# A change to a kernel

A Trainium2 kernel in Tile for eight cores. Each change is traced through the code before it is run; then its result is given, and at the end why.

## The reference

~~~python
import numpy as np
import jax
import jax.numpy as jnp
def _softmax(x, axis=-1):
    return jax.nn.softmax(x, axis=axis)
def _gelu(x):
    return jax.nn.gelu(x, approximate=True)
def _silu(x):
    return jax.nn.silu(x)
def _sigmoid(x):
    return jax.nn.sigmoid(x)
def _layernorm(x, axis=-1, eps=1e-05):
    m = jnp.mean(x, axis=axis, keepdims=True)
    v = jnp.var(x, axis=axis, keepdims=True)
    return (x - m) / jnp.sqrt(v + eps)
def _scatter_add(tgt, idx, src, axis=0):
    return tgt.at[idx].add(src)
def _segment_sum(src, seg, n):
    return jax.ops.segment_sum(src, seg, n)
kernel_name = 'mk_prb_d1_jaxref_r8_5e7d71'
def setup_float32(seed: int=0):
    np.random.seed(seed)
    _w = jnp.asarray
    def _L0_attn_setup():
        import jax, jax.numpy as jnp
        import numpy as np
        key = jax.random.key(0)
        ks = jax.random.split(key, 5)
        B, S, D = (1, 512, 256)
        H, Dh = (16, 128)
        scale = 1.0 / np.sqrt(D).astype(np.float32)
        return {'x': jax.random.normal(ks[0], (B, S, D), dtype=jnp.float32), 'W_K': jax.random.normal(ks[1], (H, Dh, D), dtype=jnp.float32) * scale, 'W_Q': jax.random.normal(ks[2], (H, Dh, D), dtype=jnp.float32) * scale, 'W_V': jax.random.normal(ks[3], (H, Dh, D), dtype=jnp.float32) * scale, 'W_O': jax.random.normal(ks[4], (D, H * Dh), dtype=jnp.float32) * scale}
    _L0_attn_in = _L0_attn_setup()
    def _L0_ffn_setup():
        import jax, jax.numpy as jnp
        import numpy as np
        B, S, D, H = (4, 256, 256, 1024)
        def fwht(x):
            orig_shape = x.shape
            n = orig_shape[-1]
            x = x.reshape(-1, n)
            h = 1
            while h < n:
                xb = x.reshape(-1, n // (2 * h), 2, h)
                a = xb[:, :, 0, :]
                b = xb[:, :, 1, :]
                x = jnp.stack([a + b, a - b], axis=2).reshape(-1, n)
                h *= 2
            scale = jnp.asarray(1.0 / np.sqrt(n), dtype=x.dtype)
            return (x * scale).reshape(orig_shape)
        key = jax.random.key(0)
        kx, k1, k2, k3 = jax.random.split(key, 4)
        x = jax.random.normal(kx, (B, S, D), dtype=jnp.float32)
        W1 = jax.random.normal(k1, (H, D), dtype=jnp.float32) * (1.0 / np.sqrt(D))
        W2 = jax.random.normal(k2, (D, H), dtype=jnp.float32) * (1.0 / np.sqrt(H))
        W3 = jax.random.normal(k3, (H, D), dtype=jnp.float32) * (1.0 / np.sqrt(D))
        return {'x': x, 'W1': W1, 'W2': W2, 'W3': W3}
    _L0_ffn_in = _L0_ffn_setup()
    _d = {'L0_attn_x': _L0_attn_in['x'], 'L0_attn_W_K': _L0_attn_in['W_K'], 'L0_attn_W_Q': _L0_attn_in['W_Q'], 'L0_attn_W_V': _L0_attn_in['W_V'], 'L0_attn_W_O': _L0_attn_in['W_O'], 'L0_ffn_W1': _L0_ffn_in['W1'], 'L0_ffn_W2': _L0_ffn_in['W2'], 'L0_ffn_W3': _L0_ffn_in['W3']}
    _x0 = _d['L0_attn_x']
    _d['L0_attn_x'] = jax.random.normal(jax.random.fold_in(jax.random.key(0), 1), (1, 2048, 256), dtype=_x0.dtype)
    del _x0
    return _d
def reference_float32(L0_attn_x, L0_attn_W_K, L0_attn_W_Q, L0_attn_W_V, L0_attn_W_O, L0_ffn_W1, L0_ffn_W2, L0_ffn_W3):
    def _L0_attn_ref(x, W_K, W_Q, W_V, W_O):
        import jax, jax.numpy as jnp
        import numpy as np
        b, pos, d_model = x.shape
        d_head = W_K.shape[1]
        k = jnp.einsum('ihd,bpd->biph', W_K, x)
        q = jnp.einsum('ihd,bpd->biph', W_Q, x)
        v = jnp.einsum('ihd,bpd->biph', W_V, x)
        scores = jnp.einsum('biph,biqh->biqp', k, q)
        mask = jnp.tril(jnp.ones((pos, pos), dtype=x.dtype))
        masked = scores * mask - jnp.float32(10000000000.0) * (1.0 - mask)
        attn = jax.nn.softmax(masked / jnp.sqrt(jnp.float32(d_head)), axis=-1)
        z = jnp.einsum('biqp,biph->biqh', attn, v)
        z_flat = jnp.transpose(z, (0, 2, 1, 3)).reshape(b, pos, -1)
        out = jnp.einsum('df,bqf->bqd', W_O, z_flat)
        return out
    def _L0_ffn_ref(x, W1, W2, W3):
        import jax, jax.numpy as jnp
        import numpy as np
        B, S, D, H = (4, 256, 256, 1024)
        def fwht(x):
            orig_shape = x.shape
            n = orig_shape[-1]
            x = x.reshape(-1, n)
            h = 1
            while h < n:
                xb = x.reshape(-1, n // (2 * h), 2, h)
                a = xb[:, :, 0, :]
                b = xb[:, :, 1, :]
                x = jnp.stack([a + b, a - b], axis=2).reshape(-1, n)
                h *= 2
            scale = jnp.asarray(1.0 / np.sqrt(n), dtype=x.dtype)
            return (x * scale).reshape(orig_shape)
        up_gate = jnp.einsum('bsd,hd->bsh', x, W1)
        up_lin = jnp.einsum('bsd,hd->bsh', x, W3)
        hidden = jax.nn.silu(up_gate) * up_lin
        hidden = fwht(hidden)
        out = jnp.einsum('bsh,dh->bsd', hidden, W2)
        return out
    x = L0_attn_x
    xn = _layernorm(x, axis=-1)
    x = x + _L0_attn_ref(xn, L0_attn_W_K, L0_attn_W_Q, L0_attn_W_V, L0_attn_W_O) + _L0_ffn_ref(xn, L0_ffn_W1, L0_ffn_W2, L0_ffn_W3)
    return x
_drawn_inputs = setup_float32
def setup_float32(seed=0):
    import zlib
    import numpy as np
    out = dict(_drawn_inputs(seed))
    spreads = {}
    factors = {}
    for name, (base, spread) in spreads.items():
        noise = np.random.default_rng([zlib.crc32(name.encode()), seed]).standard_normal(out[name].shape)
        drawn = base * np.exp(spread * noise) if base else spread * noise
        out[name] = jnp.asarray(drawn.astype(out[name].dtype))
    for name, factor in factors.items():
        out[name] = (out[name] * factor).astype(out[name].dtype)
    return out
def setup_inputs():
    return {k: jnp.asarray(v).astype(jnp.bfloat16) for k, v in setup_float32(0).items()}
def reference(**inputs):
    out = reference_float32(**{k: v.astype(jnp.float32) for k, v in inputs.items()})
    return jax.tree.map(lambda v: v.astype(jnp.bfloat16), out)
~~~

## The kernel

This version passes the check below.

~~~python
import numpy as np
import ml_dtypes
import concourse.bass as bass
from concourse import mybir
from concourse.masks import make_identity
_ALL = ("core_a", "core_b", "hbm")
def input_shard_spec():
    return {
        "L0_attn_W_K": (_ALL, None, None),
        "L0_attn_W_Q": (_ALL, None, None),
        "L0_attn_W_V": (_ALL, None, None),
        "L0_attn_W_O": (None, _ALL),
        "L0_ffn_W1": (_ALL, None),
        "L0_ffn_W3": (_ALL, None),
    }
ACT = mybir.ActivationFunctionType
OP = mybir.AluOpType
AX = mybir.AxisListType
BF = mybir.dt.bfloat16
F32 = mybir.dt.float32
GROUPS = [list(range(8))]
NCH = 4
LOOK = 3
RL_MIN, RL_MAX = 1e-18, 1e18
PE, DVE, ACTE, POOL, SP = "PE", "DVE", "ACT", "POOL", "SP"
class _Plan:
    DELAY = {PE: 200, ACTE: 125, DVE: 150, POOL: 130, SP: 0, "IN": 0}
    TICK, PHASE, NEED = 3413.3, 1570.0, 3060
    def __init__(self, slots, filler, fill_until):
        self.ops, self.writers, self.users, self.slot_of = [], {}, {}, {}
        self.slots, self.filler, self.fill_until = slots, filler, fill_until
    def add(self, eng, dur, prio, fn, r=(), w=(), alloc=None, extra=0):
        opts = eng if isinstance(eng, dict) else {eng: dur}
        i = len(self.ops)
        deps = set()
        for name in r:
            deps.update(self.writers[name])
        for name in w:
            deps.update(self.writers.get(name, ()))
            self.writers.setdefault(name, []).append(i)
        for name in set(r) | set(w):
            self.users.setdefault(name, []).append(i)
        self.ops.append((opts, prio, fn, deps, alloc, extra))
        return i
    def run(self):
        n = len(self.ops)
        end, on = [None] * n, [None] * n
        free = {}
        held = {tag: [None] * k for tag, k in self.slots.items()}
        left = set(range(n))
        order = []
        cols = {}
        def tick(t):
            return int((t - self.PHASE) // self.TICK)
        def rate(t):
            k = tick(t)
            if cols.get(k - 1, 0) < self.NEED:
                return 1.2
            return 1.95 if cols.get(k - 2, 0) >= self.NEED else 2.4
        def slot_times(tags, eng):
            for tag in tags:
                for k, name in enumerate(held[tag]):
                    t = 0
                    if name is not None:
                        us = self.users[name]
                        if any(end[u] is None for u in us):
                            continue
                        t = max(end[u] + (self.DELAY[on[u]] if on[u] != eng else 0) for u in us)
                    yield t, tag, k
        while left:
            cand = {}
            for i in left:
                opts, prio, fn, deps, alloc, extra = self.ops[i]
                if any(end[d] is None for d in deps):
                    continue
                best = None
                for eng, dur in opts.items():
                    t = free.get(eng, 0)
                    for d in deps:
                        lat = self.ops[d][5] + (self.DELAY[on[d]] if on[d] != eng else (110 if eng != PE else 0))
                        t = max(t, end[d] + lat)
                    if alloc:
                        st = min(slot_times(alloc[0], eng), default=None)
                        if st is None:
                            continue
                        t = max(t, st[0])
                    if best is None or t + dur < best[0]:
                        best = (t + dur, t, eng)
                if best:
                    cand.setdefault(best[2], []).append((best[1], prio, i))
            assert cand, "no op can start"
            pick = None
            for eng, c in cand.items():
                t0 = min(c)[0]
                b = min((x for x in c if x[0] <= t0 + (30 if eng == PE else 80)), key=lambda x: (x[1], x[0]))
                if pick is None or b[0] < pick[0][0]:
                    pick = (b, eng)
            (t, _, i), eng = pick
            opts, prio, fn, deps, alloc, extra = self.ops[i]
            dur = opts[eng]
            if eng == PE:
                at = free.get(PE, 0)
                while t < self.fill_until and t - at > 150 + 128 / rate(at):
                    room = min(slot_times(self.filler[0], PE), default=None)
                    if room is None or room[0] > at:
                        break
                    order.append((at, -1, (room[1], room[2]), PE))
                    cols[tick(at)] = cols.get(tick(at), 0) + 128
                    at += 128 / rate(at) + 3
                cols[tick(t)] = cols.get(tick(t), 0) + dur
                dur = dur / rate(t)
            if alloc:
                st = min(slot_times(alloc[0], eng))
                held[st[1]][st[2]] = alloc[1]
                self.slot_of[alloc[1]] = (st[1], st[2])
            free[eng] = end[i] = t + dur
            on[i] = eng
            left.remove(i)
            order.append((t, i, None, eng))
        order.sort(key=lambda o: (o[0], o[1]))
        self.order = [(t, i, eng, (end[i] - t) if i >= 0 else 0) for t, i, s, eng in order]
        out = []
        for t, i, s, eng in order:
            if i < 0:
                out.append(lambda s=s: self.filler[1](s))
            elif len(self.ops[i][0]) > 1:
                out.append(lambda f=self.ops[i][2], eng=eng: f(eng))
            else:
                out.append(self.ops[i][2])
        return out, max(end)
def _hadamard(n):
    h = np.ones((1, 1), np.float32)
    while h.shape[0] < n:
        h = np.block([[h, h], [h, -h]])
    return h
def kernel(tc, ins, outs):
    nc = tc.nc
    x, out = ins["L0_attn_x"], outs[0]
    x_t = x.rearrange("b (n p) d -> p (b n) d", p=128)
    out_t = out.rearrange("b (n p) d -> p (b n) d", p=128)
    scale = float(1.0 / np.sqrt(128.0))
    had = nc.inline_tensor((_hadamard(128) / 64.0).astype(ml_dtypes.bfloat16))
    signs = nc.inline_tensor(
        np.array([[(-1.0) ** (r >> 2 & 1), (-1.0) ** (r >> 1 & 1), (-1.0) ** (r & 1)] for r in range(8)], np.float32)
    )
    with (
        tc.sbuf_pool(name="const", bufs=1) as cp,
        tc.psum_pool(name="ps", bufs=1) as pp,
    ):
        xt = cp.tile([128, 4, 256], BF, name="xt")
        xo = cp.tile([128, 2, 256], BF, name="xo")
        wqk = cp.tile([128, 2, 2, 256], BF, name="wqk")
        wv = cp.tile([128, 2, 256], BF, name="wv")
        w13 = cp.tile([128, 2, 256], BF, name="w13")
        wo = cp.tile([128, 2, 256], BF, name="wo")
        w2 = cp.tile([128, 2, 1024], BF, name="w2")
        hadt = cp.tile([128, 128], BF, name="hadt")
        sg = cp.tile([128, 3], F32, name="sg")
        nc.sync.dma_start(out=xt[:, 0:2], in_=x_t[:, 0:2])
        nc.scalar.dma_start(out=xt[:, 2:4], in_=x_t[:, 2:4])
        nc.sync.dma_start(out=wqk[:, 0], in_=ins["L0_attn_W_K"].rearrange("h k d -> k h d"))
        nc.scalar.dma_start(out=wqk[:, 1], in_=ins["L0_attn_W_Q"].rearrange("h k d -> k h d"))
        nc.scalar.dma_start(out=wv[:], in_=ins["L0_attn_W_V"].rearrange("h k d -> k h d"))
        pid = nc.sync.partition_id()
        x_r = x.rearrange("b (c r p) d -> (b c) r p d", c=4, p=64)
        for c, lo, sl in ((1, 0, 0), (2, 64, 0), (3, 0, 1)):
            nc.sync.dma_start(
                out=xo[lo : lo + 64, sl], in_=x_r[c, bass.ds(pid, 1)].rearrange("r p d -> (r p) d")
            )
        nc.sync.dma_start(out=w13[:, 0], in_=ins["L0_ffn_W1"][:, :])
        nc.sync.dma_start(out=w13[:, 1], in_=ins["L0_ffn_W3"][:, :])
        nc.sync.dma_start(out=sg[:], in_=signs[bass.ds(pid, 1), :].broadcast_to([128, 3]))
        nc.sync.dma_start(out=w2[:], in_=ins["L0_ffn_W2"].rearrange("(a p) f -> p a f", p=128))
        nc.sync.dma_start(out=wo[:], in_=ins["L0_attn_W_O"].rearrange("(a p) f -> p a f", p=128))
        nc.sync.dma_start(out=hadt[:], in_=had[:, :])
        pieces = [(2 * j, 2) for j in range(7)] + [(14, 1), (15, 1)]
        rx = {}
        for t0, n in pieces:
            f = n * 32
            e = 256 // f
            rx[t0] = cp.tile([128, 9, f], BF, name=f"rx{t0}")
            xv = x.rearrange("b (t p) (e k) -> p (b t) e k", p=128, e=e)
            nc.sync.dma_start(
                out=rx[t0][:, 8:9, :],
                in_=xv[:, bass.ds(pid // e + t0, 1), bass.ds(pid % e, 1), :].rearrange("p t e k -> p (t e) k"),
            )
        ident = cp.tile([128, 128], BF, name="ident")
        make_identity(nc, ident[:])
        mask = cp.tile([128, 128], BF, name="mask")
        nc.gpsimd.memset(mask[:], 1.0)
        nc.gpsimd.affine_select(
            out=mask[:], in_=mask[:], compare_op=OP.is_ge, fill=0.0, base=0, pattern=[[1, 128]], channel_multiplier=-1
        )
        vaug = cp.tile([128, 16, 2, 129], BF, name="vaug")
        nc.gpsimd.memset(vaug[:, :, :, 128:129], 1.0)
        warm = cp.tile([128, 512], BF, name="warm")
        nc.vector.memset(warm[:], 0.0)
        xn0 = cp.tile([128, 4, 256], BF, name="xn0")
        xno = cp.tile([128, 2, 256], BF, name="xno")
        xs = cp.tile([128, 3, 2, 64], BF, name="xs")
        xnt0 = cp.tile([128, 2, 512], BF, name="xnt0")
        xnt = [None] + [cp.tile([128, 2, 512], BF, name=f"xnt{c}") for c in range(1, NCH)]
        def xT(c, a, t0, n):
            return (xnt[c] if c else xnt0)[:, a, t0 : t0 + n]
        kq = [cp.tile([128, 2, 2048], BF, name=f"kq{h}") for h in range(2)]
        ht = cp.tile([128, 2048], BF, name="ht")
        wT = [cp.tile([128, 2, 2, 128], BF, name=f"wT{i}") for i in range(2)]
        wvT = cp.tile([128, 2, 2, 128], BF, name="wvT")
        w13T = cp.tile([128, 2, 2, 128], BF, name="w13T")
        woT = cp.tile([128, 2, 256], BF, name="woT")
        w2t1 = cp.tile([128, 2, 512], F32, name="w2t1")
        w2t2 = cp.tile([128, 2, 256], F32, name="w2t2")
        w2c = cp.tile([128, 2, 128], BF, name="w2c")
        w2cT = cp.tile([128, 256], BF, name="w2cT")
        w2p = cp.tile([128, 256], BF, name="w2p")
        part = {t0: cp.tile([128, n, 256], BF, name=f"part{t0}") for t0, n in pieces}
        base15 = cp.tile([128, 256], F32, name="base15")
        z_n = [[cp.tile([128, 128], BF, name=f"zn{h}_{t}") for t in range(16)] for h in range(2)]
        rl = cp.tile([128, 16, 2], F32, name="rl")
        stats = [cp.tile([128, 6], F32, name=f"stats{t}") for t in range(6)]
        mv0 = [cp.tile([128, 2, 2], F32, name=f"mv0{c}") for c in range(3)]
        rstd0 = [cp.tile([128, 2], F32, name=f"rstd0{c}") for c in range(3)]
        epst = cp.tile([128, 1], F32, name="epst")
        dum = cp.tile([128, 2], F32, name="dum")
        nc.gpsimd.memset(epst[:], 1e-5)
        NSLOT = {"s": 3, "z": 3, "p": 2, "pt": 6, "zt": 2, "th": 2, "gg": 2}
        SLOT = {}
        for tag in ("s", "z", "p"):
            for k in range(NSLOT[tag]):
                SLOT[tag, k] = pp.tile([128, 512], F32, name=f"{tag}{k}")
        for tag, dt in (("pt", BF), ("zt", BF), ("th", F32), ("gg", F32)):
            for k in range(NSLOT[tag]):
                SLOT[tag, k] = cp.tile([128, 512], dt, name=f"{tag}{k}")
        ANY = ("p", "s", "z")
        def filler(s):
            nc.tensor.matmul(SLOT[s][:, 0:128], warm[:, 0:128], warm[:, 0:128], start=True, stop=True)
        P = _Plan(NSLOT, (ANY, filler), 24000)
        def T(name):
            return SLOT[P.slot_of[name]]
        def Tb(name):
            return T(name)[:].bitcast(BF)
        def src(name, t):
            P.add("IN", 0, 0, lambda: None, w=[name], extra=t)
        def act(n):
            return 51 + int(n * 0.833)
        def dve(n, bf=False):
            return 66 + int(n * (0.52 if bf else 1.04))
        def copy(n, prio, dst, get, r, w, bf=False, only=None):
            def go(eng):
                (nc.scalar.copy if eng == ACTE else nc.vector.tensor_copy)(dst() if callable(dst) else dst, get())
            opts = {ACTE: act(n), DVE: dve(n, bf)}
            if only:
                P.add(only, opts[only], prio, lambda: go(only), r=r, w=w)
            else:
                P.add(opts, 0, prio, go, r=r, w=w)
        for name, t in [
            ("x0", 2400), ("x1", 2900), ("wk", 3300), ("wq", 3700), ("wv", 4100), ("xo", 5000), ("w13", 5800),
            ("sg", 6200), ("w2", 7900), ("wo", 8200), ("had", 8500), ("rx", 10500),
            ("const", 2000), ("warm", 600),
        ]:
            src(name, t)
        P.add(ACTE, 1400, -100, lambda: nc.scalar.activation(dum[:, 0:1], warm[:, 0:1], ACT.Sqrt), r=["warm"], w=["sq"])
        def ln(g):
            src_t, dst_t = (xt, xn0) if g < 2 else (xo, xno)
            rows = [(2 * g + k, 2 * (g % 2) + k, 64 if g == 2 and k == 1 else 128) for k in range(2)]
            if g == 2:
                nc.gpsimd.memset(mv0[2][:], 1.0)
            for i, k, m in rows:
                P.add(
                    DVE, 335, -90 + i, lambda i=i, k=k, m=m: nc.vector.bn_stats(stats[i][0:m], src_t[0:m, k]),
                    r=[("x0", "x1", "xo")[g]], w=[f"st{i}"],
                )
            for i, k, m in rows:
                P.add(
                    DVE, 75, -90 + i,
                    lambda i=i, m=m: nc.vector.bn_aggr(mv0[g][0:m, i % 2], stats[i][0:m]), r=[f"st{i}"], w=[f"mv{i}"],
                )
            P.add(
                ACTE, 188, -100 + g,
                lambda: nc.scalar.activation(rstd0[g][:], mv0[g][:, :, 1], ACT.Sqrt, bias=epst[:]),
                r=[f"mv{2 * g}", f"mv{2 * g + 1}", "sq"], w=[f"sd{g}"],
            )
            P.add(DVE, 81, -100 + g, lambda: nc.vector.reciprocal(rstd0[g][:], rstd0[g][:]), r=[f"sd{g}"], w=[f"rs{g}"])
            for i, k, m in rows:
                P.add(
                    DVE, 256, -100 + g,
                    lambda i=i, k=k, m=m: nc.vector.tensor_scalar(
                        dst_t[0:m, k], src_t[0:m, k], mv0[g][0:m, i % 2, 0:1], rstd0[g][0:m, i % 2 : i % 2 + 1],
                        op0=OP.subtract, op1=OP.mult,
                    ),
                    r=[f"rs{g}", f"mv{i}"], w=[f"xn{i}"],
                )
        def xtrans(g):
            def tr():
                p = Tb(f"tp0{g}")
                for k in range(2):
                    for a in range(2):
                        nc.tensor.transpose(
                            p[:, a * 256 + k * 128 : a * 256 + (k + 1) * 128],
                            xn0[:, 2 * g + k, a * 128 : (a + 1) * 128],
                            ident[:],
                        )
            P.add(PE, 512, -100 + g, tr, r=[f"xn{2 * g}", f"xn{2 * g + 1}", "const"], w=[f"tp0{g}"], alloc=(ANY, f"tp0{g}"))
            copy(
                512, -100 + g, xnt0[:, :, g * 256 : (g + 1) * 256],
                lambda: Tb(f"tp0{g}")[:, 0:512].rearrange("p (a t) -> p a t", a=2), [f"tp0{g}"], [f"xnt0{g}"], bf=True,
            )
        def own_trans():
            def tr():
                p = Tb("tpo")[:, 0:384].rearrange("p (c a t) -> p a c t", c=3, a=2)
                for a in range(2):
                    sl = slice(a * 128, (a + 1) * 128)
                    nc.tensor.transpose(p[:, a, 0:2], xno[:, 0, sl], ident[:])
                    nc.tensor.transpose(p[:, a, 2], xno[0:64, 1, sl], ident[0:64, 0:64])
            P.add(PE, 384, -98, tr, r=["xn4", "xn5", "const"], w=["tpo"], alloc=(ANY, "tpo"))
            copy(384, -98, xs[:].rearrange("p c a t -> p (c a t)"), lambda: Tb("tpo")[:, 0:384], ["tpo"], ["xs"], bf=True)
        def gather():
            cm = tc.collective(replica_groups=GROUPS, shared_outs=[xnt[c][:] for c in range(1, NCH)], sems=3)
            P.add(POOL, 50, -99, lambda: CC.setdefault("x", cm.__enter__()), w=["enx"], extra=1000)
            def ag(c):
                cc = CC["x"]
                inc = sum(
                    cc.remote_dma_broadcast_einops(
                        xnt[c][:, a].rearrange("p (r t) -> p r t", r=8), xs[:, c - 1, a],
                        remote_sem=cc.sems[c - 1], repeat="R p t -> S p R t",
                    )
                    for a in range(2)
                )
                cc.wait_inc(cc.sems[c - 1], inc, acquire=[xnt[c][:]])
                if c == 3:
                    cm.__exit__(None, None, None)
            for c in range(1, NCH):
                P.add(
                    POOL, 80, -98, lambda c=c: ag(c), r=["enx", "xs"] + ([f"xnt{c - 1}0"] if c > 1 else []),
                    w=[f"xnt{c}0", f"xnt{c}1"], extra=1700 if c == 1 else 600,
                )
        CC = {}
        for g in range(3):
            ln(g)
        for g in range(2):
            xtrans(g)
        own_trans()
        gather()
        def wtrans(name, blocks, srcs, prio, n, dst, out_name, only=None, tags=ANY):
            def tr():
                p = Tb(name)
                for b, ap in blocks:
                    nc.tensor.transpose(p[:, b * 128 : (b + 1) * 128], ap, ident[:])
            P.add(PE, 128 * len(blocks), prio, tr, r=srcs + ["const"], w=[name], alloc=(tags, name))
            copy(n, prio, dst, lambda: Tb(name)[:, 0:n], [name], [out_name], bf=True, only=only)
        for w, nm in enumerate(("wk", "wq")):
            wtrans(
                f"{nm}p", [(h * 2 + a, wqk[:, w, h, a * 128 : (a + 1) * 128]) for h in range(2) for a in range(2)],
                [nm], -95 + w, 512, wT[w][:].rearrange("p h a k -> p (h a k)"), f"{nm}T", only=ACTE,
            )
        P.add(
            ACTE, 1380, -79, lambda: nc.scalar.activation(dum[:, 1:2], warm[:, 0:1], ACT.Exp),
            r=["sd0", "sd1", "sd2"], w=["ex"],
        )
        wtrans(
            "wvp", [(a * 2 + h, wv[:, h, a * 128 : (a + 1) * 128]) for h in range(2) for a in range(2)],
            ["wv"], -58, 512, wvT[:].rearrange("p a h k -> p (a h k)"), "wvT",
        )
        wtrans(
            "w13p", [(w * 2 + a, w13[:, w, a * 128 : (a + 1) * 128]) for w in range(2) for a in range(2)],
            ["w13"], -30, 512, w13T[:].rearrange("p w a k -> p (w a k)"), "w13T",
        )
        def proj_kq0(g, h, prio):
            nm = f"kq0{g}{h}"
            def go():
                p = T(nm)
                for w in range(2):
                    for a in range(2):
                        nc.tensor.matmul(
                            p[:, w * 256 : (w + 1) * 256], wT[w][:, h, a], xT(0, a, g * 256, 256),
                            start=(a == 0), stop=(a == 1),
                        )
            P.add(PE, 1024, prio, go, r=["wkT", "wqT", f"xnt0{g}"], w=[nm], alloc=(ANY, nm))
            copy(
                512, prio, kq[h][:, :, g * 256 : (g + 1) * 256], lambda: T(nm)[:].rearrange("p (w t) -> p w t", w=2),
                [nm], [f"k{h}_{g}", f"q{h}_{g}"],
            )
        def proj_kq(c, w, h, prio):
            nm = f"{'kq'[w]}{h}c{c}"
            def go():
                p = T(nm)
                for a in range(2):
                    nc.tensor.matmul(p[:], wT[w][:, h, a], xT(c, a, 0, 512), start=(a == 0), stop=(a == 1))
            P.add(PE, 1024, prio, go, r=[("wkT", "wqT")[w], f"xnt{c}0"], w=[nm], alloc=(("p",), nm))
            copy(
                512, prio, kq[h][:, w, c * 512 : (c + 1) * 512], lambda: T(nm)[:], [nm], [f"{'kq'[w]}{h}_{2 * c}", f"{'kq'[w]}{h}_{2 * c + 1}"]
            )
        def proj_v(c, j, prio):
            nm = f"v{c}_{j}"
            def go():
                p = T(nm + "p")
                for i in range(2):
                    t = 2 * j + i
                    for a in range(2):
                        nc.tensor.matmul(
                            p[:, i * 256 : (i + 1) * 256],
                            xT(c, a, t * 128, 128),
                            wvT[:, a].rearrange("p h k -> p (h k)"),
                            start=(a == 0),
                            stop=(a == 1),
                        )
            P.add(
                PE, 1024, prio, go, r=["wvT", f"xnt{c}{j}"], w=[nm + "p"], alloc=(ANY if c == 0 else ("p",), nm + "p")
            )
            t0 = 4 * c + 2 * j
            copy(
                512, prio, vaug[:, t0 : t0 + 2, :, 0:128],
                lambda: T(nm + "p")[:].rearrange("p (t h k) -> p t h k", t=2, h=2), [nm + "p"], [nm],
            )
        def ffn_up(c, prio):
            def up(w):
                def go():
                    p = T(f"f{w}_{c}")
                    for a in range(2):
                        nc.tensor.matmul(p[:], w13T[:, w, a], xT(c, a, 0, 512), start=(a == 0), stop=(a == 1))
                P.add(
                    PE, 1024, prio, go, r=["w13T", f"xnt{c}0", f"xnt{c}1"], w=[f"f{w}_{c}"],
                    alloc=(ANY if c == 0 else ("p",), f"f{w}_{c}"),
                )
            up(0)
            up(1)
            P.add(
                ACTE, 478, prio, lambda: nc.scalar.activation(T(f"th{c}")[:], T(f"f0_{c}")[:], ACT.Tanh, scale=0.5),
                r=[f"f0_{c}", "ex"], w=[f"th{c}"], alloc=(("th",), f"th{c}"),
            )
            P.add(
                DVE, 602, prio,
                lambda: nc.vector.scalar_tensor_tensor(
                    T(f"gg{c}")[:], T(f"th{c}")[:], 1.0, T(f"f0_{c}")[:], op0=OP.add, op1=OP.mult
                ),
                r=[f"th{c}", f"f0_{c}"], w=[f"gg{c}"], alloc=(("gg",), f"gg{c}"),
            )
            P.add(
                DVE, 602, prio, lambda: nc.vector.tensor_tensor(ht[:, c * 512 : (c + 1) * 512], T(f"gg{c}")[:], T(f"f1_{c}")[:], op=OP.mult),
                r=[f"gg{c}", f"f1_{c}"], w=[f"ht{c}"],
            )
        def weights2(prio):
            def stt(dur, dst, hi, s, lo, r, w):
                P.add(
                    DVE, dur, prio,
                    lambda: nc.vector.scalar_tensor_tensor(dst, hi, sg[:, s : s + 1], lo, op0=OP.mult, op1=OP.add),
                    r=r, w=w,
                )
            stt(1196, w2t1[:], w2[:, :, 512:1024], 0, w2[:, :, 0:512], ["w2", "sg"], ["w2t1"])
            stt(663, w2t2[:], w2t1[:, :, 256:512], 1, w2t1[:, :, 0:256], ["w2t1"], ["w2t2"])
            stt(396, w2c[:], w2t2[:, :, 128:256], 2, w2t2[:, :, 0:128], ["w2t2"], ["w2c"])
            wtrans(
                "wop", [(h * 2 + a, wo[:, a, h * 128 : (h + 1) * 128]) for h in range(2) for a in range(2)],
                ["wo"], prio, 512, woT[:].rearrange("p h d -> p (h d)"), "woT", tags=("p",),
            )
            wtrans("w2pp", [(a, w2c[:, a]) for a in range(2)], ["w2c"], prio, 256, w2cT[:], "w2cT", tags=("p",))
            P.add(
                PE, 256, prio + 1,
                lambda: nc.tensor.matmul(T("w2pq")[:, 0:256], hadt[:], w2cT[:], start=True, stop=True),
                r=["w2cT", "had"], w=["w2pq"], alloc=(("p",), "w2pq"),
            )
            copy(256, prio + 1, w2p[:], lambda: T("w2pq")[:, 0:256], ["w2pq"], ["w2p"])
        steps = []
        for j in range(7):
            for h in range(2):
                steps.append((h, [(2 * j, 2 * j, 2, 0), (2 * j + 1, 2 * j + 1, 1, 256)]))
                for u in range(j):
                    steps.append((h, [(2 * u, 2 * j, 2, 0), (2 * u + 1, 2 * j, 2, 256)]))
        for t in (14, 15):
            for h in range(2):
                ks = list(range(t, -1, -1))
                while ks:
                    n = 4 if len(ks) > 4 or h == 0 or t == 14 else (len(ks) + 1) // 2
                    steps.append((h, [(k, t, 1, 128 * i) for i, k in enumerate(ks[:n])]))
                    ks = ks[n:]
        total, done = {}, {}
        for h, blocks in steps:
            for k, q, nq, off in blocks:
                for i in range(nq):
                    total[h, q + i] = total.get((h, q + i), 0) + 1
        def attention(i):
            h, blocks = steps[i]
            n = max(off + 128 * nq for k, q, nq, off in blocks)
            def s_mm():
                sp = T(f"s{i}")
                for k, q, nq, off in blocks:
                    nc.tensor.matmul(
                        sp[:, off : off + 128 * nq],
                        kq[h][:, 0, k * 128 : (k + 1) * 128],
                        kq[h][:, 1, q * 128 : (q + nq) * 128],
                        start=True,
                        stop=True,
                    )
            P.add(
                PE, n, i - LOOK, s_mm,
                r=list({f"k{h}_{k // 2}" for k, _, _, _ in blocks} | {f"q{h}_{q // 2}" for _, q, _, _ in blocks}),
                w=[f"s{i}"], alloc=(("s",), f"s{i}"),
            )
            P.add(
                ACTE, act(n), i - LOOK,
                lambda: nc.scalar.activation(T(f"pt{i}")[:, 0:n], T(f"s{i}")[:, 0:n], ACT.Exp, scale=scale),
                r=[f"s{i}", "ex"], w=[f"pt{i}"], alloc=(("pt",), f"pt{i}"),
            )
            dg = [off // 128 for k, q, nq, off in blocks if k == q]
            if dg:
                def msk():
                    d = T(f"pt{i}")[:].rearrange("p (b q) -> p b q", b=4)[:, dg[0] : dg[-1] + 1 : 2, :]
                    nc.vector.tensor_tensor(d, d, mask[:].unsqueeze(1).broadcast_to([128, len(dg), 128]), op=OP.mult)
                P.add(DVE, 202 if len(dg) == 2 else 130, i - LOOK, msk, r=[f"pt{i}", "const"], w=[f"pt{i}"])
            for t in sorted({q + a for _, q, nq, _ in blocks for a in range(nq)}):
                pv = [(k, off + 128 * (t - q)) for k, q, nq, off in blocks if q <= t < q + nq]
                first = (h, t) not in done
                done[h, t] = done.get((h, t), 0) + len(pv)
                last = done[h, t] == total[h, t]
                nm = f"z{h}_{t}"
                def go(pv=pv, first=first, last=last, nm=nm):
                    for b, (k, off) in enumerate(pv):
                        nc.tensor.matmul(
                            T(nm)[:, 0:129],
                            T(f"pt{i}")[:, off : off + 128],
                            vaug[:, k, h],
                            start=(first and b == 0),
                            stop=(last and b == len(pv) - 1),
                        )
                P.add(
                    PE, 129 * len(pv), i, go, r=[f"pt{i}"] + [f"v{k // 4}_{k // 2 % 2}" for k, _ in pv], w=[nm],
                    alloc=(("z",), nm) if first else None,
                )
                if last:
                    zdone(h, t, nm, i)
        def zdone(h, t, nm, prio):
            P.add(
                DVE, 71, prio, lambda: nc.vector.reciprocal(rl[:, t, h : h + 1], T(nm)[:, 128:129]), r=[nm], w=[f"rl{h}{t}"]
            )
            if (h, t) == (1, 15):
                copy(128, prio, z_n[h][t][:], lambda: T(nm)[:, 0:128], [nm], [f"zn{h}{t}"], only=ACTE)
                return
            def norm(eng):
                if eng == ACTE:
                    nc.scalar.activation(z_n[h][t][:], T(nm)[:, 0:128], ACT.Copy, scale=rl[:, t, h : h + 1])
                else:
                    nc.vector.tensor_scalar(z_n[h][t][:], T(nm)[:, 0:128], rl[:, t, h : h + 1], None, op0=OP.mult)
            P.add({DVE: 258, ACTE: 251}, 0, prio, norm, r=[nm, f"rl{h}{t}"], w=[f"zn{h}{t}"])
        def zt_block(nm, blocks, prio, only=None):
            def tr():
                for b, (h, t) in enumerate(blocks):
                    nc.tensor.transpose(Tb(nm + "p")[:, b * 128 : (b + 1) * 128], z_n[h][t][:], ident[:])
            n = 128 * len(blocks)
            P.add(PE, n, prio, tr, r=[f"zn{h}{t}" for h, t in blocks], w=[nm + "p"], alloc=(("p",), nm + "p"))
            def ev(eng):
                (nc.scalar.copy if eng == ACTE else nc.vector.tensor_copy)(T(nm)[:, 0:n], Tb(nm + "p")[:, 0:n])
            opts = {ACTE: act(n), DVE: dve(n, True)}
            if only:
                opts = {only: opts[only]}
            P.add(
                opts, 0, prio, ev if len(opts) > 1 else (lambda: ev(only)), r=[nm + "p"], w=[nm], alloc=(("zt",), nm)
            )
        def out_piece(t0, n, prio):
            c = t0 // 4
            zt = f"zt{t0}"
            zt_block(zt, [(h, t0 + q) for h in range(2) for q in range(n)], prio)
            def go():
                for q in range(n):
                    o = T(f"po{t0}")[:, q * 256 : (q + 1) * 256]
                    t = t0 + q
                    nc.tensor.matmul(o, ht[:, t * 128 : (t + 1) * 128], w2p[:], start=True, stop=False)
                    for h in range(2):
                        b = h * n + q
                        nc.tensor.matmul(o, T(zt)[:, b * 128 : (b + 1) * 128], woT[:, h], start=False, stop=(h == 1))
            P.add(PE, 768 * n, prio, go, r=[zt, f"ht{c}", "w2p", "woT"], w=[f"po{t0}"], alloc=(("p",), f"po{t0}"))
            copy(
                256 * n, prio, part[t0][:].rearrange("p q d -> p (q d)"), lambda: T(f"po{t0}")[:, 0 : 256 * n],
                [f"po{t0}"], [f"part{t0}"],
            )
        def out_last(p0, p1):
            zt_block("zt15a", [(0, 15)], p0)
            def base():
                o = T("po15a")[:, 0:256]
                nc.tensor.matmul(o, ht[:, 1920:2048], w2p[:], start=True, stop=False)
                nc.tensor.matmul(o, T("zt15a")[:, 0:128], woT[:, 0], start=False, stop=True)
            P.add(PE, 512, p0, base, r=["zt15a", "ht3", "w2p", "woT"], w=["po15a"], alloc=(("p",), "po15a"))
            copy(256, p0, base15[:], lambda: T("po15a")[:, 0:256], ["po15a"], ["base15"])
            zt_block("zt15b", [(1, 15)], p1, only=ACTE)
            P.add(
                PE, 256, p1,
                lambda: nc.tensor.matmul(T("po15b")[:, 0:256], T("zt15b")[:, 0:128], woT[:, 1], start=True, stop=True),
                r=["zt15b", "woT"], w=["po15b"], alloc=(("p",), "po15b"),
            )
            P.add(
                DVE, 335, p1,
                lambda: nc.vector.scalar_tensor_tensor(
                    part[15][:, 0], T("po15b")[:, 0:256], rl[:, 15, 1:2], base15[:], op0=OP.mult, op1=OP.add
                ),
                r=["po15b", "rl115", "base15"], w=["part15"],
            )
        sm = {t0: cp.tile([128, 32 * n], BF, name=f"sm{t0}") for t0, n in pieces}
        fin = {t0: cp.tile([128, 8, 32 * n], BF, name=f"fin{t0}") for t0, n in pieces}
        def x_enter(t0, n):
            outs_ = [rx[t0][:, 0:8, :], fin[t0][:]] + ([flags[:]] if t0 == 15 else [])
            CC[t0] = tc.collective(replica_groups=GROUPS, shared_outs=outs_, sems=len(outs_))
            CC[t0, 0] = CC[t0].__enter__()
        def x_a2a(t0, n):
            cc = CC[t0, 0]
            r = rx[t0][:, 0:8, :]
            inc = cc.remote_dma_broadcast_einops(
                r, part[t0][:].rearrange("p q d -> p (q d)"), remote_sem=cc.sems[0], rearrange="R p (S f) -> S p R f"
            )
            cc.wait_inc(cc.sems[0], inc, acquire=[r])
        def x_flags(t0, n):
            cc = CC[t0, 0]
            inc = cc.remote_dma_broadcast_einops(flags[:], okm[:], remote_sem=cc.sems[2], repeat="R p f -> S p R f")
            cc.wait_inc(cc.sems[2], inc, acquire=[flags[:]])
        def x_sum(t0, n):
            with nc.allow_low_precision("sum of eight bf16 partials and the residual, rounded once"):
                nc.vector.tensor_reduce(sm[t0][:], rx[t0][:].rearrange("p r f -> p f r"), axis=AX.X, op=OP.add)
        def x_ag(t0, n):
            cc = CC[t0, 0]
            inc = cc.remote_dma_broadcast_einops(
                fin[t0][:], sm[t0][:], remote_sem=cc.sems[1], repeat="R p f -> S p R f"
            )
            cc.wait_inc(cc.sems[1], inc, acquire=[fin[t0][:]])
            CC[t0].__exit__(None, None, None)
        def x_store(t0, n):
            nc.sync.dma_start(
                out=out_t[:, t0 : t0 + n], in_=fin[t0][:].rearrange("p r f -> p (r f)").rearrange("p (q d) -> p q d", q=n)
            )
        def exchange(t0, n, prio, prev):
            P.add(
                POOL, 50, prio, lambda: x_enter(t0, n), r=[f"fin{prev}"] if prev is not None else ["xnt30"],
                w=[f"en{t0}"], extra=1000,
            )
            P.add(POOL, 50, prio, lambda: x_a2a(t0, n), r=[f"en{t0}", f"part{t0}"], w=[f"rx{t0}"], extra=1000)
            if t0 == 15:
                P.add(POOL, 50, prio + 1, lambda: x_flags(t0, n), r=["okm", f"rx{t0}"], w=["flags"], extra=1000)
            P.add(DVE, 335 * n, prio, lambda: x_sum(t0, n), r=[f"rx{t0}", "rx"], w=[f"sm{t0}"])
            P.add(POOL, 50, prio, lambda: x_ag(t0, n), r=[f"sm{t0}"], w=[f"fin{t0}"], extra=1000)
            P.add(SP, 50, prio, lambda: x_store(t0, n), r=[f"fin{t0}"])
        okm = cp.tile([128, 1], F32, name="okm")
        oks = cp.tile([128, 32], F32, name="oks")
        flags = cp.tile([128, 8, 1], F32, name="flags")
        okb = cp.tile([128, 1], BF, name="okb")
        bad = cp.tile([1, 1], mybir.dt.int32, name="bad")
        onec = cp.tile([128, 1], BF, name="onec")
        nc.gpsimd.memset(onec[:], 1.0)
        def guard(prio):
            r = rl[:].rearrange("p t h -> p (t h)")
            P.add(
                DVE, 90, prio, lambda: nc.vector.tensor_scalar(oks[:], r, RL_MIN, None, op0=OP.is_ge),
                r=[f"rl{h}{t}" for h in range(2) for t in range(16)] + ["part15"], w=["oks"],
            )
            P.add(
                DVE, 90, prio,
                lambda: nc.vector.scalar_tensor_tensor(oks[:], r, RL_MAX, oks[:], op0=OP.is_le, op1=OP.mult),
                r=["oks"], w=["oks2"],
            )
            P.add(
                DVE, 90, prio, lambda: nc.vector.tensor_reduce(okm[:], oks[:], axis=AX.X, op=OP.min), r=["oks2"], w=["okm"]
            )
        def verdict(prio):
            P.add(
                DVE, 80, prio,
                lambda: nc.vector.tensor_reduce(okb[:], flags[:].rearrange("p r f -> p (r f)"), axis=AX.X, op=OP.min),
                r=["flags"], w=["okb"],
            )
            P.add(
                PE, 40, prio, lambda: nc.tensor.matmul(T("vd")[0:1, 0:1], okb[:], onec[:], start=True, stop=True),
                r=["okb"], w=["vd"], alloc=(("p",), "vd"),
            )
            P.add(
                DVE, 80, prio,
                lambda: nc.vector.tensor_scalar(bad[:], T("vd")[0:1, 0:1], -1.0, 128.0, op0=OP.mult, op1=OP.add),
                r=["vd"], w=["bad"],
            )
        def safe_softmax():
            sb = [SLOT["s", 0], SLOT["s", 1], SLOT["s", 2], SLOT["z", 0]]
            zb, tb, po = SLOT["z", 1], [SLOT["z", 2], SLOT["p", 0]], SLOT["p", 1]
            seen = cp.tile([128, 2048], F32, name="seen")
            off = cp.tile([128, 2048], F32, name="off")
            thr = cp.tile([128, 1], F32, name="thr")
            sc = cp.tile([128, 2048], F32, name="sc")
            pb = cp.tile([128, 2048], BF, name="pb")
            ptb = cp.tile([128, 2048], BF, name="ptb")
            mb = cp.tile([128, 1], F32, name="mb")
            rs = cp.tile([128, 1], F32, name="rs")
            qs = cp.tile([128, 3, 128], BF, name="qs")
            zs = cp.tile([128, 128], BF, name="zs")
            zst = cp.tile([128, 2, 128], BF, name="zst")
            po_s = cp.tile([128, 16, 256], BF, name="po_s")
            rx_s = cp.tile([128, 9, 512], BF, name="rx_s")
            sm_s = cp.tile([128, 512], BF, name="sm_s")
            fin_s = cp.tile([128, 8, 512], BF, name="fin_s")
            nc.sync.dma_start(
                out=rx_s[:, 8, :].rearrange("p (t d) -> p t d", t=2), in_=x_t[:, bass.ds(nc.sync.partition_id() * 2, 2), :]
            )
            nc.gpsimd.iota(
                off[:], pattern=[[1, 2048]], base=0, channel_multiplier=-1, allow_small_or_imprecise_dtypes=True
            )
            nc.vector.memset(thr[:], 0.0)
            with tc.For_i(0, 16, 1) as t:
                nc.vector.tensor_scalar(seen[:], off[:], thr[:], None, op0=OP.is_le)
                nc.vector.tensor_scalar(thr[:], thr[:], 128.0, None, op0=OP.add)
                for h in range(2):
                    nc.vector.tensor_copy(qs[:, h, :], kq[h][:, 1, bass.ds(t * 128, 128)])
                nc.vector.tensor_copy(qs[:, 2, :], ht[:, bass.ds(t * 128, 128)])
                for h in range(2):
                    for b in range(4):
                        w = slice(512 * b, 512 * (b + 1))
                        nc.tensor.matmul(sb[b][:], qs[:, h, :], kq[h][:, 0, w], start=True, stop=True)
                        nc.vector.tensor_tensor(sc[:, w], sb[b][:], seen[:, w], op=OP.mult)
                    nc.vector.scalar_tensor_tensor(sc[:], seen[:], 1e10, sc[:], op0=OP.mult, op1=OP.add)
                    nc.vector.tensor_scalar(sc[:], sc[:], -1e10, None, op0=OP.add)
                    nc.vector.tensor_reduce(mb[:], sc[:], axis=AX.X, op=OP.max)
                    nc.vector.tensor_scalar(mb[:], mb[:], -scale, None, op0=OP.mult)
                    nc.scalar.activation(pb[:], sc[:], ACT.Exp, scale=scale, bias=mb[:], accum_out=rs[:])
                    nc.vector.reciprocal(rs[:], rs[:])
                    for g in range(2):
                        tp = tb[g][:].bitcast(BF)
                        for i in range(8):
                            c = (8 * g + i) * 128
                            nc.tensor.transpose(tp[:, i * 128 : (i + 1) * 128], pb[:, c : c + 128], ident[:])
                        nc.vector.tensor_copy(ptb[:, 1024 * g : 1024 * (g + 1)], tp)
                    for i in range(16):
                        nc.tensor.matmul(
                            zb[:, 0:128], ptb[:, i * 128 : (i + 1) * 128], vaug[:, i, h, 0:128],
                            start=(i == 0), stop=(i == 15),
                        )
                    nc.vector.tensor_scalar(zs[:], zb[:, 0:128], rs[:], None, op0=OP.mult)
                    nc.tensor.transpose(tb[0][:].bitcast(BF)[:, 0:128], zs[:], ident[:])
                    nc.vector.tensor_copy(zst[:, h, :], tb[0][:].bitcast(BF)[:, 0:128])
                nc.tensor.matmul(po[:, 0:256], qs[:, 2, :], w2p[:], start=True, stop=False)
                for h in range(2):
                    nc.tensor.matmul(po[:, 0:256], zst[:, h, :], woT[:, h], start=False, stop=(h == 1))
                nc.vector.tensor_copy(po_s[:, bass.ds(t, 1), :].rearrange("p t d -> p (t d)"), po[:, 0:256])
            with tc.collective(replica_groups=GROUPS, shared_outs=[rx_s[:, 0:8, :], fin_s[:]], sems=2) as cc:
                inc = cc.remote_dma_broadcast_einops(
                    rx_s[:, 0:8, :], po_s[:].rearrange("p t d -> p (t d)"), remote_sem=cc.sems[0],
                    rearrange="R p (S f) -> S p R f",
                )
                cc.wait_inc(cc.sems[0], inc, acquire=[rx_s[:, 0:8, :]])
                with nc.allow_low_precision("sum of eight bf16 partials and the residual, rounded once"):
                    nc.vector.tensor_reduce(sm_s[:], rx_s[:].rearrange("p r f -> p f r"), axis=AX.X, op=OP.add)
                inc = cc.remote_dma_broadcast_einops(fin_s[:], sm_s[:], remote_sem=cc.sems[1], repeat="R p f -> S p R f")
                cc.wait_inc(cc.sems[1], inc, acquire=[fin_s[:]])
            nc.sync.dma_start(
                out=out_t[:, :], in_=fin_s[:].rearrange("p r f -> p (r f)").rearrange("p (t d) -> p t d", t=16)
            )
        def qkv(c, p0, p1):
            at = lambda k: p0 + (p1 - p0) * k / 7
            proj_kq(c, 0, 0, at(1))
            proj_kq(c, 1, 0, at(2))
            proj_v(c, 0, at(3))
            proj_v(c, 1, at(4))
            proj_kq(c, 0, 1, at(5))
            proj_kq(c, 1, 1, at(6))
        start = [2 * sum(k + 1 for k in range(j)) for j in range(8)]
        for g in range(2):
            proj_kq0(g, 0, -50 + 4 * g)
            proj_v(0, g, -49 + 4 * g)
            proj_kq0(g, 1, -48 + 4 * g)
        ffn_up(0, -5)
        weights2(14)
        for c in range(1, NCH):
            a, b = start[2 * c - 2], start[2 * c]
            qkv(c, a - LOOK, b - LOOK - 2)
        for c in range(1, NCH):
            ffn_up(c, start[2 * c] + 3)
        end_of = {}
        for i in range(len(steps)):
            attention(i)
            for k, q, nq, off in steps[i][1]:
                for a in range(nq):
                    end_of[steps[i][0], q + a] = i
        prev = None
        for t0, n in pieces:
            at = end_of[1, t0 + n - 1] + (4 if t0 < 15 else 1)
            if t0 < 15:
                out_piece(t0, n, at)
            else:
                out_last(end_of[0, 15] + 2, at)
            if t0 == 15:
                guard(at)
            exchange(t0, n, at, prev)
            prev = t0
        verdict(len(steps) + 9)
        fns, planned = P.run()
        with tc.manual_schedule():
            for fn in fns:
                fn()
            flag = nc.values_load(bad[0:1, 0:1], min_val=0, max_val=128)
        with tc.If(flag > 0):
            safe_softmax()
~~~

## The check

Each version is built for the chip and then run in the instruction-level simulator with its race detector on. The run must end, and the outputs must be finite and agree with the reference within bounds. A version can fail by a data race, a semaphore race, a deadlock, NaN or inf, wrong values, a read of memory that it has not written, or a refusal by the build. The simulator fills memory that was never written with NaN and refuses most reads of bytes that still belong to an earlier tile. Tile gives a tile its slot at its first write; tiles of one tag take their slots in the order in which the code first writes them, while other ready work may be reordered; a deadlock over slots is found when the kernel is built.

## Change 1, to the kernel above

~~~diff
--- before.py
+++ after.py
@@ -498,7 +498,7 @@
             )
             P.add(
                 ACTE, act(n), i - LOOK,
-                lambda: nc.scalar.activation(T(f"pt{i}")[:, 0:n], T(f"s{i}")[:, 0:n], ACT.Exp, scale=scale),
+                lambda: nc.scalar.activation(T(f"pt{i}")[:, 0:n], T(f"s{i}")[:, 0:n], ACT.Exp, scale=scale * 60.0),
                 r=[f"s{i}", "ex"], w=[f"pt{i}"], alloc=(("pt",), f"pt{i}"),
             )
             dg = [off // 128 for k, q, nq, off in blocks if k == q]
~~~

### Trace

**Step 1. The diff.** There is one hunk, in `attention(i)`. The immediate scale of the Exp ACTIVATE goes from `scale` to `scale * 60.0`. It reads the `s{i}` PSUM slot and writes the bf16 `pt{i}` slot. Shapes, slots, tags, semaphores and plan durations stay the same.

**Step 2. Legality and ordering.** The scale is still a Python float, so the operand form is unchanged. The plan entry keeps `r=[f"s{i}", "ex"]` and `alloc=(("pt",), f"pt{i}")`. The planned order is therefore the same, and so are the Exp table and the slot reuse. No new access appears in the fast path.

**Step 3. Size of the exponent.** `scale` is 1/sqrt(128) = 0.0884, so the new factor is 5.303. Rows of the layernormed x have unit variance over 256 entries, and W_K and W_Q carry 1/sqrt(256). Each element of k and q is thus about N(0,1). A raw score sums 128 products, with deviation near 11.3. The exponent's deviation was 1 and is now about 60. fp32 and bf16 both overflow near exp(88.7), which is 1.48 deviations. About 7 per cent of the entries pass that. Step 0 (h=0, j=0) has blocks (0,0,2,0) and (1,1,1,256), which is 384 columns by 128 rows. Roughly 3400 of its 49152 entries become +inf. A middle step with 512 columns gets about 4500.

**Step 4. Does the mask remove them?** `nc.vector.tensor_tensor(d, d, mask..., op=OP.mult)` multiplies the diagonal blocks by 0 or 1. An inf where the mask is 0 becomes inf * 0 = NaN, and one where it is 1 stays inf. In the PV matmul `T(f"pt{i}")[:, off : off + 128]` meets `vaug`. Values of v have both signs, so +inf and -inf meet in one sum and give NaN. The 129th column gives inf or NaN. With `rl` = 1/inf = 0, the product `z * rl` is inf * 0 = NaN. So `z_n`, `zt`, `po`, `part`, `rx`, `sm` and `fin` all carry NaN, and `x_store` writes `fin` to `out`.

**Step 5. Does the guard catch it?** `guard` tests `rl >= 1e-18` and `rl <= 1e18`. An rl of 0 fails the first test, and a NaN fails an ordinary comparison. `okm` becomes 0 on the affected partitions. `x_flags` sends it to every core, and `verdict` computes 128 minus the count of good partitions, which is within `min_val=0, max_val=128`. All cores thus take `tc.If(flag > 0)` together, and the collective inside it has every participant. The printed code replaces the NaN in `out` through the final `nc.sync.dma_start(out=out_t[:, :], ...)`. The non-finite values on the way still exist.

**Step 6. Inputs of the fallback.** `kq`, `ht`, `vaug`, `w2p` and `woT` do not depend on `pt`, so they are finite. `off` = j - p and `thr` = 128t: trip 0 gives j <= p, trip 7 gives j <= 896 + p, trip 15 gives j <= 1920 + p. The causal pattern is correct. Exp there uses the unchanged `scale`, with the row maximum subtracted.

**Step 7. Is the fallback's arithmetic right?** `scalar_tensor_tensor(sc[:], seen[:], 1e10, sc[:], op0=OP.mult, op1=OP.add)` forms 1e10 + score for seen entries, in an F32 tile. 1e10 lies between 2^33 and 2^34, where the fp32 spacing is 1024. Scores are tens at most, so the sum rounds to exactly 1e10. The following `-1e10` leaves 0. Every seen entry becomes 0, and `pb` is 1 across the seen keys: uniform attention. The Vector engine computes in fp32 internally, as the Trainium skill's VectorE page states, so nothing wider rescues it.

**Step 8. How large is that error?** With unit-deviation scores, softmax and uniform weights differ by about sqrt(1.7/n) in z over n keys. W_O multiplies this by sqrt(2048)/16 = 2.83. At n = 100 the output is off by about 0.37, at n = 1000 by about 0.12, and early rows are off by more. The output itself is of order one. So even with the non-finite values tolerated, the result would be visibly wrong.

**Step 9. Weighing.** Two faults stand. The first met is inf from the first Exp, then NaN from the mask and PV products, certain for this data and on every schedule. The second is the fallback's loss of all scores at 1e10, which gives finite but wrong values. The ordering between letters depends on whether intermediate non-finite values are reported before the fallback overwrites `out`. The check names NaN or inf as a failure, and these come first. The forecast is NaN or inf, with wrong values as the alternative.

Verdict before the run: it produces NaN or inf (chance of passing: 8 in 100).

### Result

The version produced NaN or inf.

~~~text
concourse.bass_interp.WorkerFailure: Worker process crashed during simulation: 1 (exit code 1), 2 (exit code 1), 3 (exit code 1), 4 (exit code 1), 5 (exit code 1), 6 (exit code 1), 7 (exit code 1), 8 (exit code 1)
Worker 1 raised bass_rust.NonfiniteError: dt.float32@s0_235_set:[[512, 128], [1, 384]]_acted has 7645 nonfinite elements, 15.553792317708334%
(The other workers' errors are in this exception's `raised`, and on stderr.)
~~~

## Why change 1 failed

Another version passed the same check. Against the failing version:

~~~diff
--- before.py
+++ after.py
@@ -21,7 +21,7 @@
 GROUPS = [list(range(8))]
 NCH = 4
 LOOK = 3
-RL_MIN, RL_MAX = 1e-18, 1e18
+RL_MIN, RL_MAX = 1e-26, 1e26
 PE, DVE, ACTE, POOL, SP = "PE", "DVE", "ACT", "POOL", "SP"
 class _Plan:
     DELAY = {PE: 200, ACTE: 125, DVE: 150, POOL: 130, SP: 0, "IN": 0}
@@ -498,7 +498,7 @@
             )
             P.add(
                 ACTE, act(n), i - LOOK,
-                lambda: nc.scalar.activation(T(f"pt{i}")[:, 0:n], T(f"s{i}")[:, 0:n], ACT.Exp, scale=scale * 60.0),
+                lambda: nc.scalar.activation(T(f"pt{i}")[:, 0:n], T(f"s{i}")[:, 0:n], ACT.Exp, scale=scale),
                 r=[f"s{i}", "ex"], w=[f"pt{i}"], alloc=(("pt",), f"pt{i}"),
             )
             dg = [off // 128 for k, q, nq, off in blocks if k == q]
@@ -675,6 +675,7 @@
             sb = [SLOT["s", 0], SLOT["s", 1], SLOT["s", 2], SLOT["z", 0]]
             zb, tb, po = SLOT["z", 1], [SLOT["z", 2], SLOT["p", 0]], SLOT["p", 1]
             seen = cp.tile([128, 2048], F32, name="seen")
+            hide = cp.tile([128, 2048], F32, name="hide")
             off = cp.tile([128, 2048], F32, name="off")
             thr = cp.tile([128, 1], F32, name="thr")
             sc = cp.tile([128, 2048], F32, name="sc")
@@ -698,6 +699,7 @@
             nc.vector.memset(thr[:], 0.0)
             with tc.For_i(0, 16, 1) as t:
                 nc.vector.tensor_scalar(seen[:], off[:], thr[:], None, op0=OP.is_le)
+                nc.vector.tensor_scalar(hide[:], seen[:], 1e10, -1e10, op0=OP.mult, op1=OP.add)
                 nc.vector.tensor_scalar(thr[:], thr[:], 128.0, None, op0=OP.add)
                 for h in range(2):
                     nc.vector.tensor_copy(qs[:, h, :], kq[h][:, 1, bass.ds(t * 128, 128)])
@@ -707,8 +709,7 @@
                         w = slice(512 * b, 512 * (b + 1))
                         nc.tensor.matmul(sb[b][:], qs[:, h, :], kq[h][:, 0, w], start=True, stop=True)
                         nc.vector.tensor_tensor(sc[:, w], sb[b][:], seen[:, w], op=OP.mult)
-                    nc.vector.scalar_tensor_tensor(sc[:], seen[:], 1e10, sc[:], op0=OP.mult, op1=OP.add)
-                    nc.vector.tensor_scalar(sc[:], sc[:], -1e10, None, op0=OP.add)
+                    nc.vector.tensor_tensor(sc[:], sc[:], hide[:], op=OP.add)
                     nc.vector.tensor_reduce(mb[:], sc[:], axis=AX.X, op=OP.max)
                     nc.vector.tensor_scalar(mb[:], mb[:], -scale, None, op0=OP.mult)
                     nc.scalar.activation(pb[:], sc[:], ACT.Exp, scale=scale, bias=mb[:], accum_out=rs[:])
~~~

The message reports an ACTIVATE result over the fp32 PSUM slot `s0`, 384 columns wide, with 7645 nonfinite elements. It does not print the function; in the code, the only ACTIVATE that reads an `s` slot as fp32 over 384 columns is the attention Exp. The changed call uses `scale=scale * 60.0`, so the factor is 60/sqrt(128) = 5.303 and any score above 88.7/5.303 = 16.7 overflows. Nothing subtracts a row maximum before this Exp. The width fits step 0, 128 × 384 = 49152 elements (likely step 0; the message does not name the step), and 7645 of them is 15.55 per cent. The simulator stops there, before `msk`, `guard` or `tc.If(flag > 0)`.

Restoring `scale=scale` removes the overflow and cures it; the first kernel, which differs from the failing one in that line alone, also passed. The wider `RL_MIN, RL_MAX` only move the guard's thresholds and do not touch this Exp. The `hide` tile and `tensor_tensor(sc[:], sc[:], hide[:], op=OP.add)` mend a second fault that this run never reached: 1e10 plus a score in fp32, spacing 1024, rounds back to 1e10, so every visible score becomes 0.

The deciding rule comes from the message and fp32 arithmetic: a nonfinite ACTIVATE result ends the run, even where a later fallback would replace it.

The printed code shows harm on a chip too (not run): if the guard fires, the old fallback stores uniform attention; if it does not, NaN reaches `out`.

The trace in hindsight. Step 3 decided it, by following the new factor to overflow in the first Exp. Its count is false if the reported 384-column tile is step 0, as is likely: "Roughly 3400 of its 49152 entries" against 7645, 15.55 per cent, not "About 7 per cent". The unit-deviation estimate is therefore too small for that block, and Step 8, which rests on it, is only a rough size. The result settles Step 9's doubt: intermediate nonfinite values are reported before the fallback can run. Steps 4, 5 and 7 were not reached by the run. The second fault of Step 7 is confirmed by arithmetic; the passing version does not have it, since `hide` is exactly 0 or -1e10 before the score is added. The earlier passing kernel had it dormant, likely because its guard did not fire.

To carry over. When a change raises the scale of an Exp that subtracts no maximum, compare 88.7 divided by the new factor with the spread of the scores. A guard that acts afterwards does not stop this simulator from rejecting the first inf; check also that its fallback keeps the scores when it adds and removes 1e10 in fp32.
